# A change to a kernel

A Trainium2 kernel in raw Bass. Each change is traced through the code before it is run; then its result is given, and at the end why.

## The inputs

From the reference program:

~~~python
kernel_name = 'mk_dlrm_tower_d1_rec_r8_f7c4b3'
~~~

The reference program's inputs, by name, type and shape:

~~~text
r_dense_t: float32 [2048, 256]
ids: int32 [2048, 26]
tbl_0: float32 [12500, 64]
tbl_1: float32 [1250, 64]
tbl_2: float32 [125000, 64]
tbl_3: float32 [12500, 64]
tbl_4: float32 [1000, 64]
tbl_5: float32 [12500, 64]
tbl_6: float32 [1000, 64]
tbl_7: float32 [12500, 64]
tbl_8: float32 [125000, 64]
tbl_9: float32 [1000, 64]
tbl_10: float32 [1000, 64]
tbl_11: float32 [1000, 64]
tbl_12: float32 [1000, 64]
tbl_13: float32 [125000, 64]
tbl_14: float32 [12500, 64]
tbl_15: float32 [1250, 64]
tbl_16: float32 [1000, 64]
tbl_17: float32 [1250, 64]
tbl_18: float32 [1250, 64]
tbl_19: float32 [12500, 64]
tbl_20: float32 [12500, 64]
tbl_21: float32 [1000, 64]
tbl_22: float32 [12500, 64]
tbl_23: float32 [1000, 64]
tbl_24: float32 [1250, 64]
tbl_25: float32 [1250, 64]
W_top1: float32 [768, 512]
b_top1: float32 [512]
W_top2: float32 [512, 256]
b_top2: float32 [256]
W_top3: float32 [256, 1]
L0_rec_Wd: float32 [128, 256]
L0_rec_gd: float32 [128]
L0_rec_bd: float32 [128]
L0_rec_Ws: float32 [128, 64]
L0_rec_gs: float32 [128]
L0_rec_bs: float32 [128]
L0_rec_Wsi: float32 [32, 26]
L0_rec_gsi: float32 [32]
L0_rec_bsi: float32 [32]
L0_rec_Wl: float32 [512, 528]
L0_rec_gl: float32 [512]
L0_rec_bl: float32 [512]
~~~

## The kernel

This version passes the check below. Parts that the changes do not touch are left out, as marked.

~~~python
from contextlib import ExitStack
import numpy as np
import concourse.bass as bass
from concourse import mybir
F32 = mybir.dt.float32
I32 = mybir.dt.int32
ALU = mybir.AluOpType
ACT = mybir.ActivationFunctionType
AX = mybir.AxisListType
P = 128
B = 2048
NS = 26
D = 64
E = 128
PR = 32
MAXD = 512
KEEP = 384
DD = 256
H1, H2 = 512, 256
EPS = 1e-5
UNIT = 128
NU = B // UNIT
BLK = 64
TILES = BLK * NS // P
COLS = 2 * D
SUP = 256
NSUP = B // SUP
GRP = 16
ZC = PR + 2
C0 = 2
CZ = C0 + ZC
LOW = PR // 2
SLOTS = 7
ROW_LO = 3
ROW_HI = 5
SPLIT = LOW * ROW_LO
# ... lines 37 to 39 left out
DB = 4
GROUPS = ((0, 4), (4, 7), (7, 10), (10, 13))
PIECES = ((0, 3), (3, 5), (5, 7))
def first_sample(t):
    return P * t // NS
def mix_pieces(h):
    out = []
    for t in range(GRP * NS * h // P, (GRP * NS * (h + 1) - 1) // P + 1):
        lo = max(GRP * h, first_sample(t))
# ... lines 49 to 61 stand in the diff
def unit(s, lag):
    c = s - lag
    return c // 4 if c >= 0 and c % 4 == 0 and c // 4 < NU else None
# ... lines 65 to 87 stand in the diff
            return ctx.enter_context(nc.sbuf_tensor(name, shape, dt))
        def ps(name):
            return ctx.enter_context(nc.psum_tensor(name, [P, 512], F32))
        def sem(name):
            return ctx.enter_context(nc.semaphore(name))
        ids = sb("ids", [P, NU * 2 * TILES], I32)
# ... lines 94 to 102 left out
        mixrows = sb("mixrows", [P, TILES, PR])
        mixmask = sb("mixmask", [P, TILES, 6])
        mix_w = sb("mix_w", [P, TILES, 6, PR])
        cvec = sb("cvec", [P, PR])
        biasc = sb("biasc", [P, PR])
# ... lines 108 to 112 left out
        b1c, b2c, w3c = vecs[:, 12:16], vecs[:, 16:18], vecs[:, 18:20]
        gq = sb("gq", [P, SLOTS])
        half = sb("half", [P, SLOTS])
        bq = sb("bq", [P, QS])
        wdt = sb("wdt", [P, 2, E])
        wz = sb("wz", [P, SLOTS, MAXD])
        w1 = sb("w1", [P, KT1, H1])
        w2 = sb("w2", [P, 4, H2])
        sel = sb("sel", [P, 4, P])
# ... lines 122 to 124 left out
        wsib = prod[:, :, :].rearrange("p t c -> p (t c)")[:, 0:PR * NS].rearrange("p (v n) -> p v n", n=NS)
# ... lines 126 to 132 left out
        zbig = sb("zbig", [P, 2, CZ, 32])
        wfull = sb("wfull", [P, QS, MAXD])
        zs = sb("zs", [P, 4, SLOTS, 32])
        zr = sb("zr", [P, SLOTS, P])
        zt = sb("zt", [P, 3, SUP])
        h1 = sb("h1", [P, 4, SUP])
        h2 = sb("h2", [P, 2, SUP])
        wx = h1[:, 0:2, :].rearrange("p c b -> p (c b)")
        zn = sb("zn", [P, KEEP])
        part = sb("part", [P, MAXD])
# ... lines 143 to 146 left out
        dense = sb("dense", [P, DB, 2, SUP])
# ... lines 148 to 154 left out
        yrow = sb("yrow", [1, SUP])
        bank_t, bank_g, bank_u = ps("bank_t"), ps("bank_g"), ps("bank_u")
        bank_y = [ps("bank_y0"), ps("bank_y1")]
        bank_z = ps("bank_z")
        bank_h, bank_m = ps("bank_h"), ps("bank_m")
        last_banks = (bank_t, bank_u, bank_y[0], bank_y[1])
# ... lines 161 to 163 left out
        dense_in = [sem(f"dense_in{c}") for c in range(DB)]
        pre_v, pre_p, pre_a = sem("pre_v"), sem("pre_p"), sem("pre_a")
        late_v, late_p, part_ok, ones_ok = sem("late_v"), sem("late_p"), sem("part_ok"), sem("ones_ok")
        turned, embt_ok, grammed, prod_ok = sem("turned"), sem("embt_ok"), sem("grammed"), sem("prod_ok")
        var_ok, vclip_ok, std_ok, rstd_ok, scaled = (
            sem("var_ok"), sem("vclip_ok"), sem("std_ok"), sem("rstd_ok"), sem("scaled"))
        mixed, u_ok, projected = sem("mixed"), sem("u_ok"), sem("projected")
        y_ok, sq_ok, ssum_ok, sstd_ok, srs_ok, t_ok = (
            sem("y_ok"), sem("sq_ok"), sem("ssum_ok"), sem("sstd_ok"), sem("srs_ok"), sem("t_ok"))
        xcol_ok, z_done, zc_ok, sumcol_ok = sem("xcol_ok"), sem("z_done"), sem("zc_ok"), sem("sumcol_ok")
        zs_in, zr_ok = [sem("zs_in0"), sem("zs_in1")], sem("zr_ok")
        flat_done, hst_ok, hmv_ok, hstd_ok, hrs_ok, zn_ok = (
            sem("flat_done"), sem("hst_ok"), sem("hmv_ok"), sem("hstd_ok"), sem("hrs_ok"), sem("zn_ok"))
        znt_done, zt_ok = sem("znt_done"), sem("zt_ok")
        top1_done, h1_ok = sem("top1_done"), sem("h1_ok")
        last_done = sem("last_done")
        top2_done, h2_ok, top3_done, y_out = sem("top2_done"), sem("h2_ok"), sem("top3_done"), sem("y_out")
        x_done, xst_ok, xmv_ok, xstd_ok, xrs_ok, xn_ok, xt_done, xs_ok, sx_done, sx_ok = (
            sem("x_done"), sem("xst_ok"), sem("xmv_ok"), sem("xstd_ok"), sem("xrs_ok"), sem("xn_ok"),
            sem("xt_done"), sem("xs_ok"), sem("sx_done"), sem("sx_ok"))
        stored = sem("stored")
        N_SMALL = 9
        N_LATE = 7
        def after(eng, s, value):
            if value > 0:
                eng.wait_ge(s, value)
        block = ctx.enter_context(nc.Block())
        @block.gpsimd
        def _(pool):
            pool.wait_ge(ids_ok, 1)
            for u in range(NU):
# ... lines 195 to 200 stand in the diff
                            pool.indirect_dma_start(
                                emb[:, e, t, D * a:D * a + D], None, x_in["tables"],
                                bass.IndirectOffsetOnAxis(ap=ids[:, col:col + 1], axis=0),
                            ).then_inc(emb_in[e][c], 16)
        @block.sync
        def _(sp):
            def load_dense(i):
                after(sp, top1_done, 2 * (i - DB) + 2)
                sp.dma_start(dense[:, i % DB, :, :], x_in["dense"][:, :, SUP * i:SUP * i + SUP]
                             ).then_inc(dense_in[i % DB], 16)
            sp.dma_start(ids[:, :], x_in["ids"]).then_inc(ld_ids, 16)
            sp.dma_start(row0[:, :], x_in["row0"]).then_inc(ld_ids, 16)
            sp.dma_start(wt2[0:D, :], x_in["wst"]).then_inc(ld_small, 16)
            sp.dma_start(wt2[D:P, :], x_in["wst"]).then_inc(ld_small, 16)
            sp.dma_start(eye[:, :], x_in["eye"]).then_inc(ld_small, 16)
            sp.dma_start(gsb[:, :], x_in["gs"].partition_broadcast(P)).then_inc(ld_small, 16)
            sp.dma_start(vecs[:, :], x_in["vecs"]).then_inc(ld_small, 16)
            sp.dma_start(wdt[:, :, :], x_in["wdt"]).then_inc(ld_small, 16)
            sp.dma_start(mixrows[:, :, :], x_in["mixrows"]).then_inc(ld_small, 16)
            sp.dma_start(mixmask[:, :, :], x_in["mixmask"]).then_inc(ld_small, 16)
            sp.dma_start(wsib, x_in["wsi"].partition_broadcast(P)).then_inc(ld_small, 16)
            load_dense(0)
            sp.dma_start(wfull[:, :, :], x_in["wfull"]).then_inc(ld_late, 16)
            sp.dma_start(bq[:, :], x_in["bq"]).then_inc(ld_late, 16)
            sp.dma_start(wz[:, :, :], x_in["wrows"]).then_inc(ld_late, 16)
            sp.dma_start(gq[:, :], x_in["gq"]).then_inc(ld_late, 16)
            sp.dma_start(half[:, :], x_in["half"]).then_inc(ld_late, 16)
            sp.dma_start(wx, x_in["wx"]).then_inc(ld_late, 16)
            sp.dma_start(sel[:, :, :], x_in["sel"]).then_inc(ld_late, 16)
            for i in range(1, DB):
                load_dense(i)
            sp.dma_start(w1[:, :, :], x_in["w1"]).then_inc(ld_mlp, 16)
            sp.dma_start(w2[:, :, :], x_in["w2"]).then_inc(ld_mlp, 16)
            def move_products(u):
                b = u % 2
# ... lines 236 to 242 stand in the diff
                    sp.dma_start(zs[SPLIT:P, j], zbig[high:end, b, 1:1 + ROW_HI * SLOTS, :]
                                 ).then_inc(zs_in[b], 16)
            for s in range(STEPS):
# ... lines 246 to 252 stand in the diff
        @block.tensor
        def _(pe):
            pe.wait_ge(pre_v, 3)
            pe.transpose(bank_t[:, 0:P], wt2[:, :], eye[:, :]).then_inc(pre_p, 1)
            pe.wait_ge(pre_a, 1)
            pe.matmul(bank_u[:, 0:D], wc2[:, :], wc2[:, 0:D], start=True, stop=True).then_inc(pre_p, 1)
            pe.wait_ge(pre_a, 3)
            def turn(u, k):
                e, (t0, t1) = u % EB, GROUPS[k]
                pe.wait_ge(emb_in[e][k], 16 * 2 * (t1 - t0) * (u // EB + 1))
                after(pe, embt_ok, 4 * u + k)
                for t in range(t0, t1):
                    mm = pe.transpose(bank_t[:, P * (t - t0):P * (t - t0) + P], emb[:, e, t, :], eye[:, :])
                mm.then_inc(turned, 1)
# ... lines 267 to 274 stand in the diff
                                   start=True, stop=True)
                mm.then_inc(grammed, 1)
            def mix(u, h):
                e = u % EB
                pieces = mix_pieces(h)
                if u == 0 and h == 0:
                    pe.wait_ge(pre_v, 9)
                pe.wait_ge(scaled, 4 * u + h + 1)
                after(pe, u_ok, 4 * u + h)
                for c, (t, lo, cnt) in enumerate(pieces):
                    o = PR * (lo - GRP * h)
                    w0 = PR * (lo - first_sample(t))
                    mm = pe.matmul(
                        bank_u[:, o:o + PR * cnt], emb[:, e, t, :],
                        mix_w[:, t, :, :].rearrange("p s v -> p (s v)")[:, w0:w0 + PR * cnt],
                        start=(c == 0), stop=(c == len(pieces) - 1), skip_group_check=True)
                mm.then_inc(mixed, 1)
            def project(u, h):
                pe.wait_ge(u_ok, 4 * u + h + 1)
                after(pe, y_ok, 2 * (4 * u + h))
                for a in range(2):
                    q = slice(D * a, D * a + D)
                    mm = pe.matmul(bank_y[a][:, :], proj[q, :], us[q, h % 2, :], start=True, stop=True)
                mm.then_inc(projected, 1)
            def products(u, h):
                pe.wait_ge(t_ok, 4 * u + h + 1)
                pe.wait_ge(xcol_ok, u + 1)
                after(pe, zc_ok, 4 * u + h)
                for g in range(2 * GRP // 4):
                    for j in range(4):
                        one = tt[:, u % 2, 2 * GRP * h + 4 * g + j, :]
                        mm = pe.matmul(bank_z[PR * j:PR * j + PR, ZC * g:ZC * g + ZC], one[:, C0:ZC], one,
                                       start=True, stop=True)
                mm.then_inc(z_done, 1)
            def flat(u, piece):
                s0, s1 = PIECES[piece]
                if piece == 0:
# ... lines 312 to 318 stand in the diff
                if s1 == SLOTS:
                    mm.then_inc(flat_done, 1)
            def turn_z(u):
                pe.wait_ge(zn_ok, u + 1)
                for c in range(3):
                    mm = pe.transpose(bank_h[:, P * c:P * c + P], zn[:, P * c:P * c + P], eye[:, :])
                mm.then_inc(znt_done, 1)
            def top1(j, piece):
                if piece == 0:
                    pe.wait_ge(zt_ok, 2 * j + 2)
                    pe.wait_ge(sx_ok, min(j + 3, NSUP))
                    after(pe, y_out, j)
                    if j == 0:
                        pe.wait_ge(ld_mlp, 32)
                if piece == 2:
                    pe.wait_ge(h1_ok, 2 * j + 1)
                for c in ((0,), (1,), (2, 3))[piece]:
                    for t in (3, 4, 0, 1, 2):
                        rhs = zt[:, t, :] if t < 3 else dense[:, j % DB, t - 3, :]
                        mm = pe.matmul(bank_m[:, SUP * (c % 2):SUP * (c % 2) + SUP],
                                       w1[:, t, P * c:P * c + P], rhs, start=(t == 3), stop=(t == 2))
                if piece > 0:
# ... lines 341 to 359 stand in the diff
                after(pe, y_out, j)
                for c in range(2):
                    for t in range(4):
                        mm = pe.matmul(bank_m[:, SUP * c:SUP * c + SUP], w2[:, t, P * c:P * c + P],
                                       h1[:, t, :], start=(t == 0), stop=(t == 3))
                mm.then_inc(top2_done, 1)
            def top3(j):
                pe.wait_ge(h2_ok, j + 1)
                for c in range(2):
                    mm = pe.matmul(bank_m[0:1, 0:SUP], w3c[:, c:c + 1], h2[:, c, :],
                                   start=(c == 0), stop=(c == 1))
                mm.then_inc(top3_done, 1)
            def dense_x(i):
# ... lines 373 to 380 stand in the diff
                                       wdt[:, c, :], start=(c == 0), stop=(c == 1))
                mm.then_inc(x_done, 1)
            def turn_x(i):
                pe.wait_ge(xn_ok, 2 * i + 2)
                for a in range(2):
                    mm = pe.transpose(bank_m[:, P * a:P * a + P], xb[:, a, :], eye[:, :])
                mm.then_inc(xt_done, 1)
            def sum_x(i):
                pe.wait_ge(xs_ok, i + 1)
# ... lines 390 to 439 stand in the diff
                if u is not None:
                    turn_z(u)
# ... lines 442 to 450 stand in the diff
            A = nc.scalar.activation
            act.wait_ge(pre_p, 1)
            act.copy(wc2[:, :], bank_t[:, 0:P]).then_inc(pre_a, 1)
            act.wait_ge(pre_p, 2)
            act.wait_ge(ones_ok, 1)
            act.mul(gram_w[0:D, 0:D], bank_u[0:D, 0:D], 1.0 / E).then_inc(pre_a, 1)
            act.mul(gram_w[D:P, D:P], bank_u[D:P, 0:D], 1.0 / E).then_inc(pre_a, 1)
            def rows_out(u, k):
                act.wait_ge(turned, 4 * u + k + 1)
                after(act, grammed, 4 * u + k - 1)
                w = P * (GROUPS[k][1] - GROUPS[k][0])
                act.copy(embt[:, k % 2, 0:w], bank_t[:, 0:w]).then_inc(embt_ok, 1)
            def root_e(u, k):
                act.wait_ge(vclip_ok, 4 * u + k + 1)
                c = slice(2 * GROUPS[k][0], 2 * GROUPS[k][1])
                A(std[:, c], var[:, c], ACT.Sqrt).then_inc(std_ok, 1)
            def mixed_out(u, h):
                act.wait_ge(mixed, 4 * u + h + 1)
                after(act, projected, 4 * u + h - 1)
                act.copy(us[:, h % 2, :], bank_u[:, :]).then_inc(u_ok, 1)
            def squares(u, h):
                act.wait_ge(y_ok, 2 * (4 * u + h) + 2)
                after(act, ssum_ok, 4 * u + h)
                A(sq[:, :, :], tt[:, u % 2, 2 * GRP * h:2 * GRP * h + 2 * GRP, C0:ZC], ACT.Square
                  ).then_inc(sq_ok, 1)
            def root_s(u, h):
                act.wait_ge(ssum_ok, 4 * u + h + 1)
                A(sstd[:, h % 2, :], ssum[:, h % 2, :], ACT.Sqrt, bias=epsc[:, 0:1], scale=1.0 / PR
                  ).then_inc(sstd_ok, 1)
            def products_out(u, h):
                act.wait_ge(z_done, 4 * u + h + 1)
                if h == 0:
                    after(act, zs_in[u % 2], 8 * 16 * (u // 2))
                act.copy(zbig[:, u % 2, C0:CZ, 8 * h:8 * h + 8],
                         bank_z[:, 0:8 * ZC].rearrange("p (g c) -> p c g", c=ZC)).then_inc(zc_ok, 1)
            def z_rows(u):
                act.wait_ge(zs_in[u % 2], 8 * 16 * (u // 2 + 1))
                after(act, flat_done, u)
                act.copy(zr[:, :, :].rearrange("p s (j g) -> p s j g", j=4),
                         zs[:, :, :, :].rearrange("p j s g -> p s j g")).then_inc(zr_ok, 1)
            def xcol(u):
                act.wait_ge(xs_ok, u // 2 + 1)
                after(act, z_done, 4 * (u - 1))
                act.copy(tt[:, u % 2, :, 0], xs[:, UNIT * (u % 2):UNIT * (u % 2) + UNIT]).then_inc(xcol_ok, 1)
            def place_sum_x(u):
                act.wait_ge(sx_ok, u // 2 + 1)
                after(act, zs_in[u % 2], 8 * 16 * (u // 2))
                for j in range(4):
                    rows = slice(PR * j, PR * j + PR)
                    ins = act.copy(zbig[rows, u % 2, 0, :], xsum[rows, u % 2, j, :])
                ins.then_inc(sumcol_ok, 1)
            def root_x(i):
                act.wait_ge(xmv_ok, i + 1)
                A(xstd[:, :], xmv[:, :, 1], ACT.Sqrt, bias=epsc[:, 0:1]).then_inc(xstd_ok, 1)
            def gains_x(i):
                act.wait_ge(xt_done, i + 1)
                after(act, sx_done, i)
                after(act, xcol_ok, 2 * i)
                A(xs[:, :].rearrange("p (a g j) -> p a j g", a=2, j=4),
                  bank_m[:, 0:SUP].rearrange("p (a j g) -> p a j g", a=2, j=4),
                  ACT.Identity, scale=gdcol, bias=bdcol).then_inc(xs_ok, 1)
            def sum_x_out(i):
                act.wait_ge(sx_done, i + 1)
                after(act, sumcol_ok, 2 * i)
                act.copy(xsum[:, :, :, :], bank_m[:, SUP:2 * SUP].rearrange("p (a g j) -> p a j g", a=2, j=4)
                         ).then_inc(sx_ok, 1)
            def root_h(u):
                act.wait_ge(hmv_ok, u + 1)
                A(hstd[:, :], hmv[:, 1:2], ACT.Sqrt, bias=epsc[:, 0:1]).then_inc(hstd_ok, 1)
            def gains_z(u):
                act.wait_ge(znt_done, u + 1)
                if u % 2 == 0:
                    after(act, top1_done, u)
                for c in range(3):
                    ins = A(zt[:, c, P * (u % 2):P * (u % 2) + P], bank_h[:, P * c:P * c + P], ACT.Identity,
                            scale=glc[:, c:c + 1], bias=blc[:, c:c + 1])
                ins.then_inc(zt_ok, 1)
            def relu1(j, pair):
                act.wait_ge(top1_done, 2 * j + pair + 1)
                if pair == 0:
                    after(act, top2_done, j)
                for c in (2 * pair, 2 * pair + 1):
# ... lines 533 to 544 stand in the diff
                for c in range(2):
                    ins = A(h2[:, c, :], bank_m[:, SUP * c:SUP * c + SUP], ACT.Relu,
                            bias=b2c[:, c:c + 1])
                ins.then_inc(h2_ok, 1)
            def store_y(j):
                act.wait_ge(top3_done, j + 1)
                after(act, stored, 16 * j)
                act.copy(yrow[:, :], bank_m[0:1, 0:SUP]).then_inc(y_out, 1)
                act.wait_ge(y_out, j + 1)
                act.dma_start(out[:, SUP * j:SUP * j + SUP], yrow[:, :]).then_inc(stored, 16)
            for s in range(STEPS):
# ... lines 556 to 566 stand in the diff
                    relu1(j, 0)
# ... lines 568 to 599 stand in the diff
                c = chunk(s, CHAIN_AT)
                if c:
                    root_s(*c)
# ... lines 603 to 609 stand in the diff
        @block.vector
        def _(dve):
            TT = dve.tensor_tensor
            dve.memset(epsc[:, :], EPS)
            dve.memset(ones[:, :], 1.0)
            dve.memset(gram_w[:, :], 0.0)
            dve.memset(zbig[:, :, 1, :], 1.0)
# ... lines 617 to 619 left out
            TT(drawn, drawn,
               row0[:, :].unsqueeze(1).broadcast_to([P, NU, 2 * TILES]), ALU.add).then_inc(ids_ok, 1)
            dve.wait_ge(ld_small, 16 * N_SMALL)
            dve.wait_ge(ones_ok, 1)
            dve.tensor_reduce(small[:, 0:1], wt2[:, :], AX.X, ALU.add).then_inc(pre_v, 1)
# ... lines 625 to 629 left out
            TT(proj[:, :], wt2[:, :], gsb[:, :], ALU.mult)
            dve.tensor_reduce(small[:, 2:2 + TILES], mixrows[:, :, :], AX.X, ALU.add).then_inc(pre_v, 1)
            dve.tensor_reduce(cvec[:, :], wsib, AX.X, ALU.add).then_inc(pre_v, 1)
            dve.wait_ge(pre_v, 5)
            dve.scalar_tensor_tensor(out=mixrows[:, :, :],
                                     in0=small[:, 2:2 + TILES].unsqueeze(2).broadcast_to([P, TILES, PR]),
                                     scalar=-1.0 / PR, in1=mixrows[:, :, :], op0=ALU.mult, op1=ALU.add
                                     ).then_inc(pre_v, 1)
            dve.tensor_reduce(small[:, 16:17], cvec[:, :], AX.X, ALU.add).then_inc(pre_v, 1)
            dve.wait_ge(pre_v, 7)
            dve.scalar_tensor_tensor(out=biasc[:, :], in0=small[:, 16:17].broadcast_to([P, PR]),
                                     scalar=-1.0 / PR, in1=cvec[:, :], op0=ALU.mult, op1=ALU.add
                                     ).then_inc(pre_v, 1)
            for s in range(6):
                ins = TT(mix_w[:, :, s, :], mixrows[:, :, :],
                         mixmask[:, :, s:s + 1].broadcast_to([P, TILES, PR]), ALU.mult)
            ins.then_inc(pre_v, 1)
# ... lines 647 to 653 stand in the diff
                    for q in range(1, QS):
                        dve.wait_ge(part_ok, q)
                        dve.scalar_tensor_tensor(out=part[:, :], in0=wfull[:, q, :], scalar=bq[:, q:q + 1],
                                                 in1=part[:, :], op0=ALU.mult, op1=ALU.add).then_inc(part_ok, 1)
                    dve.wait_ge(part_ok, QS)
                    dve.tensor_scalar(small[:, 18:19], bpcol, E / 2.0, None, ALU.mult)
                    dve.tensor_scalar(sel[:, 0:2, :], sel[:, 0:2, :], gpcol, None, ALU.mult)
# ... lines 661 to 681 stand in the diff
                TT(prod[:, t0:t1, :].rearrange("p t c -> p (t c)"), bank_g[:, 0:COLS * (t1 - t0)],
                   emb[:, u % EB, t0:t1, :].rearrange("p t c -> p (t c)"), ALU.mult).then_inc(prod_ok, 1)
            def reduce_e(u, k):
                t0, t1 = GROUPS[k]
                c = slice(2 * t0, 2 * t1)
                dve.wait_ge(prod_ok, 4 * u + k + 1)
                dve.tensor_reduce(var[:, c], prod[:, t0:t1, :].rearrange("p t (a d) -> p (t a) d", a=2), AX.X,
                                  ALU.add).then_inc(var_ok, 1)
                dve.wait_ge(var_ok, 4 * u + k + 1)
                dve.tensor_scalar(var[:, c], var[:, c], 0.0, EPS, ALU.max, ALU.add).then_inc(vclip_ok, 1)
# ... lines 692 to 698 stand in the diff
                TT(rows, rows, rstd.unsqueeze(2).broadcast_to([P, 2 * (t1 - t0), D]), ALU.mult
                   ).then_inc(scaled, 1)
            def add_bias(u, h):
                dve.wait_ge(projected, 4 * u + h + 1)
                if h == 0:
                    after(dve, z_done, 4 * (u - 1))
                if u == 0 and h == 0:
                    dve.wait_ge(pre_v, 10)
                for a in range(2):
                    q0 = GRP * (2 * h + a)
                    TT(tt[:, u % 2, q0:q0 + GRP, C0:ZC],
                       bank_y[a][:, :].rearrange("p (q v) -> p q v", v=PR),
                       biasc[:, :].unsqueeze(1).broadcast_to([P, GRP, PR]), ALU.add).then_inc(y_ok, 1)
            def sum_s(u, h):
                dve.wait_ge(sq_ok, 4 * u + h + 1)
# ... lines 714 to 721 stand in the diff
                TT(y, y, srs.unsqueeze(2).broadcast_to([P, 2 * GRP, PR]), ALU.mult).then_inc(t_ok, 1)
            def stats_x(i):
                dve.wait_ge(x_done, i + 1)
                for a in range(2):
                    ins = dve.bn_stats(xst[:, a, :], bank_m[:, E * a:E * a + E])
                ins.then_inc(xst_ok, 1)
                dve.wait_ge(xst_ok, i + 1)
                for a in range(2):
                    ins = dve.bn_aggr(xmv[:, a, :], xst[:, a, :])
                ins.then_inc(xmv_ok, 1)
            def norm_x(i):
# ... lines 733 to 735 left out
                after(dve, xt_done, i)
                for a in range(2):
                    dve.tensor_scalar(xb[:, a, :], bank_m[:, E * a:E * a + E], xmv[:, a, 0:1], xrs[:, a:a + 1],
                                      ALU.subtract, ALU.mult).then_inc(xn_ok, 1)
            def stats_h(u):
                dve.wait_ge(flat_done, u + 1)
                dve.bn_stats(hst[:, :], bank_h[:, :]).then_inc(hst_ok, 1)
                dve.wait_ge(hst_ok, u + 1)
                dve.bn_aggr(hmv[:, :], hst[:, :]).then_inc(hmv_ok, 1)
            def norm_h(u):
                dve.wait_ge(hstd_ok, u + 1)
                dve.reciprocal(hrs[:, :], hstd[:, :]).then_inc(hrs_ok, 1)
                dve.wait_ge(hrs_ok, u + 1)
                after(dve, znt_done, u)
                dve.tensor_scalar(zn[:, :], bank_h[:, 0:KEEP], hmv[:, 0:1], hrs[:, :],
                                  ALU.subtract, ALU.mult).then_inc(zn_ok, 1)
            for s in range(STEPS):
# ... lines 753 to 759 stand in the diff
                if c:
                    add_bias(*c)
                if u is not None:
                    norm_h(u)
                if i is not None:
                    norm_x(i)
                c = chunk(s, SCALE_AT)
# ... lines 767 to 769 left out
                c = chunk(s, CHAIN_AT)
                if c:
                    sum_s(*c)
                c = chunk(s, SCALE_AT)
                if c:
                    scale_e(*c)
                c = chunk(s, CHAIN_AT)
# ... lines 777 to 779 left out
def order():
    g, j = np.divmod(np.arange(UNIT), 4)
    return (UNIT * np.arange(NU)[:, None] + 32 * j + g).reshape(-1)
def kernel(**inputs):
# ... lines 784 to 788 left out
    by_unit = g["ids"][at].reshape(NU, 4, 2, GRP, NS).transpose(0, 2, 1, 3, 4)
    row = np.arange(BLK * NS).reshape(TILES, P).T
    starts = np.concatenate([[0], np.cumsum([t.shape[0] for t in tables])[:-1]]).astype(np.int32)
    first = np.array([first_sample(t) for t in range(TILES)])
    p, q = np.meshgrid(np.arange(PR), np.arange(PR), indexing="ij")
# ... lines 794 to 796 left out
    wfull = wl[pair].reshape(PR, 4, QS, MAXD).transpose(1, 0, 2, 3).reshape(P, QS, MAXD)
    part, slot = np.meshgrid(np.arange(P), np.arange(SLOTS), indexing="ij")
    low = part < SPLIT
    vec = np.where(low, part // ROW_LO, LOW + (part - SPLIT) // ROW_HI)
    col = np.where(low, SLOTS * (part % ROW_LO), 1 + SLOTS * ((part - SPLIT) % ROW_HI)) + slot
    mixed = (col >= 4) & ~(low & (col >= 4 + LOW))
# ... lines 803 to 808 left out
    wx = np.zeros((P, MAXD), np.float32)
    wx[0:PR] = wl[of_x]
    sel = np.zeros((P, 4, P), np.float32)
# ... lines 812 to 815 left out
        sel[v, 3, 0] = 1.0
    dense_t = g["r_dense_t"].T
    w1 = g["W_top1"]
    w1 = np.concatenate([w1[0:KEEP], w1[MAXD:MAXD + DD]], axis=0)
    def tiles_of(w):
        return w.reshape(w.shape[0] // P, P, w.shape[1]).transpose(1, 0, 2)
    def cols(v, n):
# ... lines 823 to 826 left out
        return np.repeat(v.reshape(4, QS), PR, axis=0)
# ... lines 828 to 851 left out
        "w1": tiles_of(w1),
        "w2": tiles_of(g["W_top2"]),
        "dense": tiles_of(dense_t),
# ... lines 855 to 866 left out
~~~

## The check

Each version is built for the chip and then run in the instruction-level simulator with its race detector on. The run must end, and the outputs must be finite and agree with the reference within bounds. A version can fail by a data race, a semaphore race, a deadlock, NaN or inf, wrong values, a read of memory that it has not written, or a refusal by the build. The simulator fills memory that was never written with NaN and refuses most reads of bytes that still belong to an earlier tile.

## Change 1, to the kernel above

~~~diff
--- before.py
+++ after.py
@@ -49,13 +49,14 @@
         hi = min(GRP * (h + 1) - 1, (P * t + P - 1) // NS)
         out.append((t, lo, hi - lo + 1))
     return out
-TURN_AT, GRAM_AT, SCALE_AT, MIX_AT, PROJ_AT, CHAIN_AT, PROD_AT, ZOUT_AT = 2, 3, 4, 4, 5, 6, 7, 8
-XCOL_AT, MOVE_AT, FLAT_AT, TURNZ_AT, GAINZ_AT = 6, 11, 13, 16, 17
-DENSEX_AT, TURNX_AT, SUMX_AT = 1, 2, 3
-TOP1_AT, TOP2_AT, TOP3_AT = (22, 23, 24), 28, 29
+TURN_AT, GRAM_AT, SCALE_AT, MIX_AT, PROJ_AT, CHAIN_AT, PROD_AT, ZOUT_AT = 1, 2, 2, 2, 3, 3, 4, 4
+XCOL_AT, SUMCOL_AT, MOVE_AT, FLAT_AT, TURNZ_AT, GAINZ_AT = 2, 3, 7, 9, 12, 13
+TOP1_AT, TOP2_AT, TOP3_AT = (18, 19, 20), 24, 25
 LAST = NSUP - 1
-OPEN_AT, CLOSE_AT = 8 * LAST + 17, 8 * LAST + 21
-STEPS = CLOSE_AT + 4
+TAIL = 8 * LAST + 8
+LAST1_AT, LAST2_AT, LAST3_AT = (TAIL + 5, TAIL + 9), (TAIL + 8, TAIL + 10), (TAIL + 9, TAIL + 11)
+RELU1_AT, RELU2_AT = (TAIL + 6, TAIL + 10), (TAIL + 9, TAIL + 11)
+STEPS = TAIL + 13
 def chunk(s, lag):
     c = s - lag
     return (c // 4, c % 4) if 0 <= c < 4 * NU else None
@@ -65,23 +66,33 @@
 def sup(s, lag):
     c = s - lag
     return c // 8 if c >= 0 and c % 8 == 0 and c // 8 < NSUP else None
-def top1_of(s, piece):
-    j = sup(s, TOP1_AT[piece])
-    return j if j is not None and j < LAST else None
+def x_of(s, part):
+    if s == part:
+        return 0
+    i = sup(s, part - 3)
+    return i if i else None
+def top1_of(s, part):
+    if s == TAIL + (2, 2, 3)[part]:
+        return LAST - 1
+    j = sup(s, TOP1_AT[part])
+    return j if j is not None and j < LAST - 1 else None
 def top2_of(s):
-    if s == CLOSE_AT + 1:
-        return LAST
-    if s == OPEN_AT:
+    if s == TAIL + 4:
         return LAST - 1
     j = sup(s, TOP2_AT)
     return j if j is not None and j < LAST - 1 else None
 def top3_of(s):
-    if s == CLOSE_AT + 2:
-        return LAST
-    if s == OPEN_AT + 2:
+    if s == TAIL + 6:
         return LAST - 1
     j = sup(s, TOP3_AT)
     return j if j is not None and j < LAST - 1 else None
+def gains_z_of(s):
+    if s == TAIL + 4:
+        return NU - 2
+    u = unit(s, GAINZ_AT)
+    return u if u is not None and u != NU - 2 else None
+def half_of(s, steps):
+    return steps.index(s) if s in steps else None
 def dlrm(nc, x_in, out):
     with ExitStack() as ctx:
         def sb(name, shape, dt=F32):
@@ -195,6 +206,7 @@
                 e = u % EB
                 for c, (t0, t1) in enumerate(GROUPS):
                     after(pool, mixed, 4 * (u - EB) + min(c + 2, 4))
+                    after(pool, mixed, 4 * u + c - 2)
                     for t in range(t0, t1):
                         for a in range(2):
                             col = 2 * TILES * u + 2 * t + a
@@ -236,7 +248,7 @@
                 sp.wait_ge(zc_ok, 4 * (u + 1))
                 sp.wait_ge(sumcol_ok, u + 1)
                 after(sp, zr_ok, u)
-                for j in range(4):
+                for j in range(4 if u < NU - 1 else 2):
                     low, high, end = PR * j, PR * j + LOW, PR * j + PR
                     sp.dma_start(zs[0:SPLIT, j], zbig[low:high, b, 0:ROW_LO * SLOTS, :]
                                  ).then_inc(zs_in[b], 16)
@@ -246,7 +258,7 @@
                 u = unit(s, MOVE_AT)
                 if u is not None:
                     move_products(u)
-                i = top2_of(s)
+                i = sup(s, TOP2_AT)
                 if i is not None and i + DB < NSUP:
                     load_dense(i + DB)
             sp.wait_ge(stored, 16 * NSUP)
@@ -267,8 +279,7 @@
             def gram(u, k):
                 t0, t1 = GROUPS[k]
                 pe.wait_ge(embt_ok, 4 * u + k + 1)
-                after(pe, t_ok, 4 * u + k + GRAM_AT - CHAIN_AT + 1)
-                after(pe, scaled, 4 * u + k + GRAM_AT - SCALE_AT + 1)
+                after(pe, scaled, 4 * u + k)
                 for t in range(t0, t1):
                     o = P * (t - t0)
                     mm = pe.matmul(bank_g[:, o:o + P], embt[:, k % 2, o:o + P], gram_w[:, :],
@@ -312,7 +323,7 @@
                     pe.wait_ge(zr_ok, u + 1)
                     after(pe, zt_ok, u)
                     if u == 0:
-                        pe.wait_ge(late_v, 5)
+                        pe.wait_ge(late_v, 7)
                 for s in range(s0, s1):
                     mm = pe.matmul(bank_h[:, :], zr[:, s, :], wz[:, s, :],
                                    start=(s == 0), stop=(s == SLOTS - 1))
@@ -341,19 +352,48 @@
                     mm.then_inc(top1_done, 1)
             def open_last():
                 pe.wait_ge(y_ok, 8 * NU)
-                pe.wait_ge(u_ok, 4 * NU)
-                pe.wait_ge(embt_ok, 4 * NU)
                 for c in range(4):
                     for t in (3, 4):
-                        pe.matmul(last_banks[c][:, 0:SUP], w1[:, t, P * c:P * c + P],
-                                  dense[:, LAST % DB, t - 3, :], start=(t == 3), stop=False)
-            def close_last():
-                pe.wait_ge(zt_ok, NU)
+                        pe.matmul(last_banks[c][:, 0:UNIT], w1[:, t, P * c:P * c + P],
+                                  dense[:, LAST % DB, t - 3, UNIT:2 * UNIT], start=(t == 3), stop=False)
+            def last1(a):
+                cols = slice(UNIT * a, UNIT * a + UNIT)
+                pe.wait_ge(zt_ok, NU - 1 + a)
+                if a == 0:
+                    pe.wait_ge(scaled, 4 * NU)
                 for c in range(4):
-                    for t in range(3):
-                        mm = pe.matmul(last_banks[c][:, 0:SUP], w1[:, t, P * c:P * c + P], zt[:, t, :],
-                                       start=False, stop=(t == 2))
-                    mm.then_inc(last_done, 1)
+                    if a == 0:
+                        o, first = bank_g[:, UNIT * c:UNIT * c + UNIT], (3, 4)
+                    else:
+                        o, first = last_banks[c][:, 0:UNIT], ()
+                    for t in first + (0, 1, 2):
+                        rhs = zt[:, t, cols] if t < 3 else dense[:, LAST % DB, t - 3, cols]
+                        mm = pe.matmul(o, w1[:, t, P * c:P * c + P], rhs, start=(t == 3), stop=(t == 2))
+                    if a == 1:
+                        mm.then_inc(last_done, 1)
+                if a == 0:
+                    mm.then_inc(top1_done, 1)
+            def last2(a):
+                cols = slice(UNIT * a, UNIT * a + UNIT)
+                pe.wait_ge(h1_ok, 2 * LAST + 1 + a)
+                if a == 0:
+                    pe.wait_ge(y_out, LAST)
+                else:
+                    pe.wait_ge(h2_ok, LAST + 1)
+                for c in range(2):
+                    for t in range(4):
+                        mm = pe.matmul(bank_m[:, UNIT * c:UNIT * c + UNIT], w2[:, t, P * c:P * c + P],
+                                       h1[:, t, cols], start=(t == 0), stop=(t == 3))
+                mm.then_inc(top2_done, 1)
+            def last3(a):
+                cols = slice(UNIT * a, UNIT * a + UNIT)
+                pe.wait_ge(h2_ok, LAST + 1 + a)
+                pe.wait_ge(t_ok, 4 * NU)
+                pe.wait_ge(zc_ok, 4 * NU)
+                for c in range(2):
+                    mm = pe.matmul(bank_z[0:1, cols], w3c[:, c:c + 1], h2[:, c, cols],
+                                   start=(c == 0), stop=(c == 1))
+                mm.then_inc(top3_done, 1)
             def top2(j):
                 pe.wait_ge(h1_ok, 2 * j + 2)
                 pe.wait_ge(sx_ok, min(j + 4, NSUP))
@@ -373,8 +413,6 @@
                 pe.wait_ge(dense_in[i % DB], 16 * (i // DB + 1))
                 after(pe, sx_ok, i)
                 after(pe, h1_ok, 2 * (i - 2))
-                if i == 1:
-                    pe.wait_ge(late_v, 5)
                 for a in range(2):
                     for c in range(2):
                         mm = pe.matmul(bank_m[:, E * a:E * a + E], dense[:, i % DB, c, P * a:P * a + P],
@@ -390,50 +428,59 @@
                 pe.matmul(bank_m[:, SUP:2 * SUP], ones[:, :], xs[:, :], start=True, stop=True
                           ).then_inc(sx_done, 1)
             def late(s):
+                if s == 4:
+                    pe.wait_ge(late_v, 2)
+                    pe.matmul(bank_h[:, :], sel[:, 0, :], part[:, :], start=True, stop=True).then_inc(late_p, 1)
+                if s == 5:
+                    pe.wait_ge(late_v, 4)
+                    pe.matmul(bank_h[:, :], sel[:, 1, :], part[:, :], start=True, stop=True).then_inc(late_p, 1)
                 if s == 6:
-                    pe.wait_ge(late_v, 2)
-                    pe.wait_ge(sx_ok, 1)
-                    pe.matmul(bank_h[:, :], sel[:, 0, :], part[:, :], start=True, stop=True)
-                    pe.matmul(bank_m[:, :], sel[:, 1, :], part[:, :], start=True, stop=True).then_inc(late_p, 1)
+                    pe.wait_ge(late_v, 5)
+                    pe.matmul(bank_h[:, :], sel[:, 2, :], part[:, :], start=True, stop=True).then_inc(late_p, 1)
                 if s == 7:
-                    pe.wait_ge(late_v, 4)
-                    pe.matmul(bank_h[:, :], sel[:, 2, :], part[:, :], start=True, stop=True)
-                    pe.matmul(bank_m[:, :], sel[:, 3, :], wx, start=True, stop=True).then_inc(late_p, 1)
+                    pe.wait_ge(late_v, 6)
+                    pe.matmul(bank_h[:, :], sel[:, 3, :], wx, start=True, stop=True).then_inc(late_p, 1)
             for s in range(STEPS):
+                c = chunk(s, PROJ_AT)
+                if c:
+                    project(*c)
+                c = chunk(s, GRAM_AT)
+                if c:
+                    gram(*c)
                 c = chunk(s, PROD_AT)
                 if c:
                     products(*c)
-                c = chunk(s, PROJ_AT)
-                if c:
-                    project(*c)
-                c = chunk(s, TURN_AT)
-                if c:
-                    turn(*c)
-                if s == OPEN_AT:
-                    top2(LAST - 1)
+                a = half_of(s, LAST1_AT)
+                if a is not None:
+                    last1(a)
+                if s == TAIL + 5:
                     open_last()
                 for piece in range(3):
+                    j = top1_of(s, piece)
+                    if j is not None:
+                        top1(j, piece)
                     u = unit(s, FLAT_AT + piece)
                     if u is not None:
                         flat(u, piece)
-                    j = top1_of(s, piece)
-                    if j is not None:
-                        top1(j, piece)
-                if s == CLOSE_AT:
-                    close_last()
                 j = top3_of(s)
                 if j is not None:
                     top3(j)
                 j = top2_of(s)
-                if j is not None and s != OPEN_AT:
+                if j is not None:
                     top2(j)
-                i = sup(s, DENSEX_AT)
+                a = half_of(s, LAST2_AT)
+                if a is not None:
+                    last2(a)
+                a = half_of(s, LAST3_AT)
+                if a is not None:
+                    last3(a)
+                i = x_of(s, 0)
                 if i is not None:
                     dense_x(i)
-                i = sup(s, TURNX_AT)
+                i = x_of(s, 1)
                 if i is not None:
                     turn_x(i)
-                i = sup(s, SUMX_AT)
+                i = x_of(s, 2)
                 if i is not None:
                     sum_x(i)
                 u = unit(s, TURNZ_AT)
@@ -442,9 +489,9 @@
                 c = chunk(s, MIX_AT)
                 if c:
                     mix(*c)
-                c = chunk(s, GRAM_AT)
-                if c:
-                    gram(*c)
+                c = chunk(s, TURN_AT)
+                if c:
+                    turn(*c)
                 late(s)
         @block.scalar
         def _(act):
@@ -533,12 +580,41 @@
                     ins = A(h1[:, c, :], bank_m[:, SUP * (c % 2):SUP * (c % 2) + SUP],
                             ACT.Relu, bias=b1c[:, c:c + 1])
                 ins.then_inc(h1_ok, 1)
-            def relu_last():
-                act.wait_ge(top2_done, LAST)
+            def last_relu1(a):
+                cols = slice(UNIT * a, UNIT * a + UNIT)
+                if a == 0:
+                    act.wait_ge(top1_done, 2 * LAST + 1)
+                    act.wait_ge(top2_done, LAST)
                 for c in range(4):
-                    act.wait_ge(last_done, c + 1)
-                    ins = A(h1[:, c, :], last_banks[c][:, 0:SUP], ACT.Relu, bias=b1c[:, c:c + 1])
-                ins.then_inc(h1_ok, 2)
+                    if a == 1:
+                        act.wait_ge(last_done, c + 1)
+                    o = last_banks[c][:, 0:UNIT] if a else bank_g[:, UNIT * c:UNIT * c + UNIT]
+                    ins = A(h1[:, c, cols], o, ACT.Relu, bias=b1c[:, c:c + 1])
+                ins.then_inc(h1_ok, 1)
+            def last_relu2(a):
+                cols = slice(UNIT * a, UNIT * a + UNIT)
+                act.wait_ge(top2_done, LAST + 1 + a)
+                act.wait_ge(top3_done, LAST)
+                for c in range(2):
+                    ins = A(h2[:, c, cols], bank_m[:, UNIT * c:UNIT * c + UNIT], ACT.Relu, bias=b2c[:, c:c + 1])
+                ins.then_inc(h2_ok, 1)
+            def last_store():
+                act.wait_ge(top3_done, LAST + 2)
+                act.wait_ge(stored, 16 * LAST)
+                act.copy(yrow[:, :], bank_z[0:1, 0:SUP]).then_inc(y_out, 1)
+                act.wait_ge(y_out, LAST + 1)
+                act.dma_start(out[:, SUP * LAST:SUP * LAST + SUP], yrow[:, :]).then_inc(stored, 16)
+            def move_rest():
+                b = (NU - 1) % 2
+                act.wait_ge(zc_ok, 4 * NU)
+                act.wait_ge(sumcol_ok, NU)
+                act.wait_ge(zr_ok, NU - 1)
+                for j in range(2, 4):
+                    low, high, end = PR * j, PR * j + LOW, PR * j + PR
+                    act.dma_start(zs[0:SPLIT, j], zbig[low:high, b, 0:ROW_LO * SLOTS, :]
+                                  ).then_inc(zs_in[b], 16)
+                    act.dma_start(zs[SPLIT:P, j], zbig[high:end, b, 1:1 + ROW_HI * SLOTS, :]
+                                  ).then_inc(zs_in[b], 16)
             def relu2(j):
                 act.wait_ge(top2_done, j + 1)
                 after(act, top3_done, j)
@@ -556,11 +632,11 @@
                 c = chunk(s, PROJ_AT)
                 if c:
                     mixed_out(*c)
-                c = chunk(s, ZOUT_AT)
-                if c:
-                    products_out(*c)
-                u = unit(s, GAINZ_AT)
-                if u is not None:
+                c = chunk(s, GRAM_AT)
+                if c:
+                    rows_out(*c)
+                u = gains_z_of(s)
+                if u is not None and u != NU - 2:
                     gains_z(u)
                 j = top1_of(s, 2)
                 if j is not None:
@@ -568,32 +644,40 @@
                 j = top1_of(s - 1, 2)
                 if j is not None:
                     relu1(j, 1)
-                if s == CLOSE_AT + 1:
-                    relu_last()
                 j = top2_of(s - 1)
                 if j is not None:
                     relu2(j)
                 j = top3_of(s - 1)
                 if j is not None:
                     store_y(j)
-                i = sup(s - 1, TURNX_AT)
+                a = half_of(s, RELU1_AT)
+                if a is not None:
+                    last_relu1(a)
+                a = half_of(s, RELU2_AT)
+                if a is not None:
+                    last_relu2(a)
+                if s == TAIL + 12:
+                    last_store()
+                i = x_of(s - 1, 1)
                 if i is not None:
                     gains_x(i)
-                i = sup(s - 1, SUMX_AT)
+                i = x_of(s - 1, 2)
                 if i is not None:
                     sum_x_out(i)
-                c = chunk(s, GRAM_AT)
-                if c:
-                    rows_out(*c)
                 u = unit(s, TURNZ_AT)
                 if u is not None:
                     root_h(u)
-                i = sup(s, TURNX_AT)
+                i = x_of(s, 1)
                 if i is not None:
                     root_x(i)
                 c = chunk(s, CHAIN_AT)
                 if c:
                     squares(*c)
+                c = chunk(s, ZOUT_AT)
+                if c:
+                    products_out(*c)
+                    if c == (NU - 1, 3):
+                        move_rest()
                 c = chunk(s, SCALE_AT)
                 if c:
                     root_e(*c)
@@ -603,7 +687,11 @@
                 u = unit(s, XCOL_AT)
                 if u is not None:
                     xcol(u)
+                u = unit(s, SUMCOL_AT)
+                if u is not None:
                     place_sum_x(u)
+                if gains_z_of(s) == NU - 2:
+                    gains_z(NU - 2)
                 u = unit(s - 1, MOVE_AT)
                 if u is not None:
                     z_rows(u)
@@ -647,7 +735,7 @@
             dve.wait_ge(pre_v, 9)
             dve.tensor_scalar(biasc[:, :], biasc[:, :], bscol, None, ALU.mult).then_inc(pre_v, 1)
             def late(s):
-                if s == 4:
+                if s == 3:
                     dve.wait_ge(ld_late, 16 * N_LATE)
                     TT(gq[:, :], gq[:, :], half[:, :], ALU.mult).then_inc(late_v, 1)
                     dve.tensor_scalar(part[:, :], wfull[:, 0, :], bq[:, 0:1], None, ALU.mult).then_inc(part_ok, 1)
@@ -661,21 +749,17 @@
                     dve.tensor_scalar(sel[:, 3, :], sel[:, 3, :], bpcol, None, ALU.mult)
                     dve.wait_ge(late_v, 1)
                     dve.tensor_scalar(gq[:, :], gq[:, :], growcol, None, ALU.mult).then_inc(late_v, 1)
-                if s == 5:
+                if s == 4:
                     dve.wait_ge(late_v, 2)
                     dve.tensor_scalar(sel[:, 2, :], sel[:, 2, :], small[:, 18:19], None, ALU.mult)
                     for q in range(SLOTS):
                         ins = dve.tensor_scalar(wz[:, q, :], wz[:, q, :], gq[:, q:q + 1], None, ALU.mult)
                     ins.then_inc(late_v, 1)
-                if s == 6:
-                    dve.wait_ge(late_v, 3)
-                    dve.wait_ge(late_p, 1)
-                    TT(wz[:, 2, :], wz[:, 2, :], bank_h[:, :], ALU.add)
-                    TT(wz[:, 3, :], wz[:, 3, :], bank_m[:, :], ALU.add).then_inc(late_v, 1)
-                if s == 7:
-                    dve.wait_ge(late_p, 2)
-                    TT(wz[:, 1, :], wz[:, 1, :], bank_h[:, :], ALU.add)
-                    TT(wz[:, 0, :], wz[:, 0, :], bank_m[:, :], ALU.add).then_inc(late_v, 1)
+                if s in (5, 6, 7, 8):
+                    q = (2, 3, 1, 0)[s - 5]
+                    dve.wait_ge(late_v, s - 2)
+                    dve.wait_ge(late_p, s - 4)
+                    TT(wz[:, q, :], wz[:, q, :], bank_h[:, :], ALU.add).then_inc(late_v, 1)
             def times_e(u, k):
                 t0, t1 = GROUPS[k]
                 dve.wait_ge(grammed, 4 * u + k + 1)
@@ -692,7 +776,7 @@
             def scale_e(u, k):
                 t0, t1 = GROUPS[k]
                 dve.wait_ge(std_ok, 4 * u + k + 1)
-                rstd = bank_g[:, 2 * GRP:2 * GRP + 2 * (t1 - t0)]
+                rstd = bank_g[:, 0:2 * (t1 - t0)]
                 dve.reciprocal(rstd, std[:, 2 * t0:2 * t1]).then_inc(rstd_ok, 1)
                 dve.wait_ge(rstd_ok, 4 * u + k + 1)
                 rows = emb[:, u % EB, t0:t1, :].rearrange("p t (a d) -> p (t a) d", a=2)
@@ -714,8 +798,8 @@
                 dve.tensor_reduce(ssum[:, h % 2, :], sq[:, :, :], AX.X, ALU.add).then_inc(ssum_ok, 1)
             def scale_t(u, h):
                 dve.wait_ge(sstd_ok, 4 * u + h + 1)
-                after(dve, prod_ok, min(4 * u + h + CHAIN_AT - SCALE_AT + 1, 4 * NU))
-                srs = bank_g[:, 0:2 * GRP]
+                after(dve, zc_ok, 4 * u + h)
+                srs = bank_z[:, 512 - 2 * GRP:512]
                 dve.reciprocal(srs, sstd[:, h % 2, :]).then_inc(srs_ok, 1)
                 dve.wait_ge(srs_ok, 4 * u + h + 1)
                 y = tt[:, u % 2, 2 * GRP * h:2 * GRP * h + 2 * GRP, C0:ZC]
@@ -753,7 +837,7 @@
                 u = unit(s, TURNZ_AT)
                 if u is not None:
                     stats_h(u)
-                i = sup(s, TURNX_AT)
+                i = x_of(s, 1)
                 if i is not None:
                     stats_x(i)
                 c = chunk(s, CHAIN_AT)
~~~

### Trace

1. Hunks in order.
 - Lags: TURN 1; GRAM, SCALE and MIX 2; PROJ and CHAIN 3; PROD and ZOUT 4; TAIL = 64, STEPS = 77.
 - Helpers: `x_of`, `top1_of`, `top2_of`, `top3_of`, `gains_z_of`, `half_of`.
 - Pool: an added wait on `mixed`.
 - SP: the last unit moves only j = 0, 1; `load_dense` follows `sup(s, TOP2_AT)`.
 - Besides `embt_ok`, `gram` waits only `scaled`; `flat(0)` waits `late_v` 7.
 - The last super-block is split into halves over bank_g, last_banks, bank_m and bank_z.
 - `dense_x` loses a `late_v` wait; the late matmuls all go to bank_h.
 - PE order changes; ACT gains `last_relu1`, `last_relu2`, `last_store`, `move_rest` and a new order.
 - DVE: late steps shift, `rstd` goes to bank_g[0:], `srs` goes to bank_z[480:512].

2. Does the tight pipeline deadlock? At step s, PE issues project(s-3), gram(s-2), products(s-4), flat/top work, x work, turn_z, mix(s-2), turn(s-1), late. ACT runs mixed_out(s-3), rows_out(s-2), gains and relus, x work, root_h, root_x, squares(s-3), products_out(s-4), root_e(s-2), root_s(s-3), xcol. DVE's printed lines run add_bias(s-3), norm_h, norm_x, sum_s(s-3), scale_e(s-2). The `times_e`, `reduce_e`, `scale_t` and `late` calls sit in left-out lines that the diff does not alter.
 Take s = 10. project(7) needs mixed_out(7), ACT's first item, fed by mix(7) at PE step 9. gram(8) needs rows_out(8), fed by turn(8) at PE step 9. add_bias(7) needs project(7); squares(7) needs add_bias(7). products_out(6) needs products(6), ahead of mix on PE. mix(8) needs scale_e(8), which needs root_e(8), whose predecessors on ACT all hang on PE work ahead of mix. turn(9) needs `embt_ok` 9, given by rows_out(8). No cycle.

3. Is bank_g safe with fewer waits? gram(c) has `after(pe, scaled, 4 * u + k)`, so scale_e(c-1) has finished with `rstd`. scale_e(c) overwrites columns 0:8 only after `std_ok`, which follows `vclip_ok`, which follows `prod_ok`, so times_e(c) has read the bank. `srs` no longer lives there, so the removed `t_ok` wait has no object.

4. Is bank_z safe with `srs`? The products fill 8 x 34 = 272 columns, disjoint from 480:512, but the bank is shared, and the Trainium skill makes collisions a matter of bank and quadrant, not address. `after(dve, zc_ok, 4 * u + h)` means products_out(c-1) has read and products(c-1) has written before the reciprocal. products(c) has `pe.wait_ge(t_ok, 4 * u + h + 1)`, after the multiply that reads `srs`. The next reciprocal's overwrite follows `zc_ok`, which follows `z_done` and so `t_ok`. For the cycle question, scale_t(7) at step 10 needs products(6) at PE step 10, which is ahead of any PE item waiting on later DVE work. The two constraints meet exactly.

5. x path. dense_x runs at s = 0, 5, 13, ..., 53; turn_x at 1, 6, 14; sum_x at 2, 7, 15. gains_x(1) at ACT step 7 needs `xcol_ok` 2: xcol(1) is at step 6. sum_x_out(1) at step 8 needs `sumcol_ok` 2: place_sum_x(1) is at 7. xcol(2) at 10 needs `xs_ok` 2, given at 7. place_sum_x(0) at 3 follows sum_x_out(0) in the same ACT step.
 bank_m then goes top1 (s mod 8 = 2, 3, 4), dense_x 5, turn_x 6, sum_x 7, top2 0, top3 1. dense_x(7) at 53 waits `h1_ok` 10, from relu1(4,1) at ACT 53; top2(4) at 56 waits `sx_ok` 8, from ACT 56; top1(5) at 58 waits `y_out` 5, from store_y(4) at ACT 58. Every handover is a wait in both directions.

6. Late chain: late_v reaches 2 at DVE step 3 and 3 at step 4. PE step 4 writes bank_h (late_p 1). DVE 5 waits late_v 3 and late_p 1 and gives 4; PE 5 waits 4; DVE 6 gives 5; PE 6 waits 5; DVE 7 gives 6; PE 7 waits 6; DVE 8 gives 7. sel 0, 1, 2, 3 feed wz rows 2, 3, 1, 0, the same pairing as the removed lines. flat(0) at step 9 waits 7. bank_m is not used by it, so the dropped `dense_x` wait has nothing left to guard.

7. Pool: group c waits for `mixed` 4u+c-2, that is mix(4u+c-3), at PE step 4u+c-1, while turn(4u+c) is at 4u+c+1. No cycle. mix h reads tiles 0-3, 3-6, 6-9, 9-12, so mix(h) needs groups only up to h, all scaled.

8. z path. move(u) needs products_out(u,3) at ACT 4u+7; z_rows(u) is at 4u+8; flat(u) at 4u+9 to 4u+11; turn_z at 4u+12; gains_z at 4u+13, early enough in ACT's step for flat(u+1) at the same step. gains_z(2) at 21 waits `top1_done` 2, given at 20.
 Does splitting the last move over SP and ACT break the `zs_in` count? SP gives 4 DMAs and ACT 4, and z_rows(15) waits 8*16*8 = 1024, the full total. Both issuers wait `zr_ok` 15 (z_rows(14) at ACT 64), and `move_rest` waits `zc_ok` 64 and `sumcol_ok` 16. Only the full sum can release the wait, in any completion order.

9. Tail on bank_m and zt. top1(6) runs at 66, 66, 67 with `zt_ok` 14 from gains_z(13) at 65 and `y_out` 6 from store_y(5) at 66. relu1(6) is at 67 and 68; top2(6) at 68; relu2(6) at 69; top3(6) at 70; store_y(6) at 71. gains_z(14) comes late in ACT 68, after root_h(14), and turn_z(14) is PE 68; it waits `top1_done` 14. gains_z(15) at 73 writes columns 128:256, away from last1(0)'s reads.

10. Last halves. last1(0) at 69 waits `zt_ok` 15 and `scaled` 64, so bank_g is free; its mm brings `top1_done` to 15, which last_relu1(0) at 70 awaits with `top2_done` 7, so h1 is free. open_last at 69 drops the `u_ok` and `embt_ok` waits: does anything still hold bank_u and bank_t? project(15,3) made PE itself wait `u_ok` 64, and gram(15,3) `embt_ok` 64, both earlier on that queue; `y_ok` 128 covers the y banks.
 The open groups in four separate banks see no other start before last1(1) adds t = 0..2 with start=False, which is the accumulation rule in the Trainium skill's PSUM page.

11. last2(0) at 72: `h1_ok` 15, `y_out` 7. last_relu2(0) at 73 follows gains_z(15) on ACT, which needs turn_z(15) at PE 72. last1(1) at 73: `zt_ok` 16. last3(0): `h2_ok` 8. At 74, last_relu1(1) waits `last_done` 1..4, then last2(1) waits `h1_ok` 16 and `h2_ok` 8. At 75, relu2 half 1, then last3(1) with `h2_ok` 9. last_store at 76 < 77 waits `top3_done` 9 = 7 + 2 and `stored` 112. last3(1)'s start clears bits in bank_z, not the first half's data, so columns 0:128 survive. SP's final wait, 128, is met by eight stores.

12. Remaining: dense slot 3 for i = 7 is loaded at SP step 48 after `top1_done` 8 (step 44), before dense_x(7) at 53. `sstd` and `ssum` slots alternate on h%2; root_s(c) waits sum_s(c). Since DVE runs its queue in FIFO order per the Trainium skill, and scale_t(c-2) waited on `srs_ok`, its read of `sstd` has finished.

13. No fault found. The riskiest new access is `srs` in bank_z beside products and products_out; `after(dve, zc_ok, 4 * u + h)` closes it on one side and products' `t_ok` wait on the other. The remaining doubt is the left-out DVE calls and the two queues sharing `zs_in[1]`. The forecast is a pass.

Verdict before the run: it passes the check (chance of passing: 84 in 100).

### Result

The version passed the check. It also gave the right result on a Trainium2 chip.

## Why change 1 passed

A near version deadlocked:

~~~text
DeadlockException: Deadlock detected!
simulate(): machine quiescent with 14 timeline(s) still parked — deadlock:
  Core 0: ACT waits for DVE, DVE waits for ACT.
  Core 0: ACT is stuck at I-5894 (Activation, kernel.py:510): vclip_ok (Sem133) is 4 and must be >= 5. DVE I-7471 (TensorScalarPtr, kernel.py:775) would add 1, but comes 6 instructions after I-7461, where DVE is stuck; 59 more instructions would add to it.
  Core 0: DVE is stuck at I-7461 (Reciprocal, kernel.py:818): xstd_ok (Sem171) is 1 and must be >= 2. ACT I-5896 (Activation, kernel.py:548) would add 1, but comes 1 instruction after I-5894, where ACT is stuck; 6 more instructions would add to it.
[cut]
~~~

From that version to this one (the hunks that bear on the fault; 12 others are left out):

~~~diff
--- before.py
+++ after.py
@@ -665,15 +665,4 @@
                 if i is not None:
                     sum_x_out(i)
-                c = chunk(s, CHAIN_AT)
-                if c:
-                    squares(*c)
-                c = chunk(s, ZOUT_AT)
-                if c:
-                    products_out(*c)
-                    if c == (NU - 1, 3):
-                        move_rest()
-                c = chunk(s, SCALE_AT)
-                if c:
-                    root_e(*c)
                 u = unit(s, TURNZ_AT)
                 if u is not None:
@@ -682,4 +671,15 @@
                 if i is not None:
                     root_x(i)
+                c = chunk(s, CHAIN_AT)
+                if c:
+                    squares(*c)
+                c = chunk(s, ZOUT_AT)
+                if c:
+                    products_out(*c)
+                    if c == (NU - 1, 3):
+                        move_rest()
+                c = chunk(s, SCALE_AT)
+                if c:
+                    root_e(*c)
                 c = chunk(s, CHAIN_AT)
                 if c:
~~~

A chunk's `root_e` runs at every step from 2 to 65, so every `root_x` after the first shares its step with one, and the order of the ACT queue decides whether the step can finish. In the loop, `norm_x` comes on DVE before both `SCALE_AT` slots. The `reduce_e` call is in left-out lines, but the message places the clip that raises `vclip_ok` 6 instructions after the stuck Reciprocal. `norm_x` needs `xstd_ok` from `root_x`, and `root_e` needs `vclip_ok`. ACT must therefore issue `root_x` before `root_e`, and here it does: `root_x(i)` stands before `squares`, `products_out` and `root_e`. `root_x` itself needs only `xmv_ok`, from `stats_x`, which is earlier on DVE.

The near version put that block, `root_e` included, ahead of `root_h` and `root_x`. At s = 6, `chunk(s, SCALE_AT)` is (1, 0) and `x_of(6, 1)` is 1. ACT stopped in `root_e(1, 0)` with `vclip_ok` 4 of 5. DVE stopped at the Reciprocal with `xstd_ok` 1 of 2, one ACT instruction behind the stuck one. Each held the other's producer behind it. At s = 1 `root_x(0)` had no `root_e` beside it, so the first meeting is s = 6.

The rule comes from the code and the message: on two in-order queues, no wait may stand ahead of an instruction that the other queue needs in order to reach the increment that the wait is for.

The trace in hindsight. No single step decided the forecast. Step 2 lists the ACT order that matters, "root_h, root_x, squares(s-3), products_out(s-4), root_e(s-2)", but tests it at s = 10, where neither `root_x` nor `root_h` runs; the meetings are at 6, 14, ... for `root_x` and 12, 16, ... for `root_h`. Step 5 follows the x path through PE and ACT and leaves out `norm_x` against `reduce_e`. Step 13 ranks `srs` in bank_z as riskiest, while the near run broke on queue order. Steps 2 and 4 rest on left-out DVE calls, a doubt the trace states. The pass settles for the simulator, and the chip run for that run, the doubts over those calls and over two queues sharing `zs_in[1]`.

To carry over. When lags are shortened or blocks reordered on in-order queues, run the loop by hand at a step where the occasional work (here `root_x` with `norm_x`) meets the regular chunk work, and check that each wait's producer is not behind a wait on the other queue that itself needs an instruction behind the first wait.
